# Move the later layer-norm applications from the Vector engine to the Scalar engine, with Pool preparing the scale and bias

A Trainium2 kernel in raw Bass, reviewed for correctness before it was run.

## The reference

~~~python
import numpy as np
import jax
import jax.numpy as jnp
def _softmax(x, axis=-1):
    return jax.nn.softmax(x, axis=axis)
def _gelu(x):
    return jax.nn.gelu(x, approximate=True)
def _silu(x):
    return jax.nn.silu(x)
def _sigmoid(x):
    return jax.nn.sigmoid(x)
def _layernorm(x, axis=-1, eps=1e-05):
    m = jnp.mean(x, axis=axis, keepdims=True)
    v = jnp.var(x, axis=axis, keepdims=True)
    return (x - m) / jnp.sqrt(v + eps)
def _scatter_add(tgt, idx, src, axis=0):
    return tgt.at[idx].add(src)
def _segment_sum(src, seg, n):
    return jax.ops.segment_sum(src, seg, n)
kernel_name = 'mk_hybrid_d1_jaxref_r8_ac2b22'
def setup_inputs(seed: int=0):
    np.random.seed(seed)
    _w = jnp.asarray
    def _L0_attn_a_setup():
        import jax, jax.numpy as jnp
        import numpy as np
        DIM = 128
        DIM_HEADS = 128
        HEADS = 8
        DHEAD = DIM_HEADS // HEADS
        EPS = 1e-06
        def _l2norm(t, axis=-1):
            n = jnp.sqrt(jnp.sum(t * t, axis=axis, keepdims=True))
            return t / jnp.maximum(n, 1e-12)
        key = jax.random.key(seed)
        k1, k2, k3 = jax.random.split(key, 3)
        x = jax.random.normal(k1, (8, 512, DIM), dtype=jnp.float32)
        norm_weight = jnp.ones((DIM,), dtype=jnp.float32)
        w_qkv = jax.random.normal(k2, (3 * DIM_HEADS, DIM), dtype=jnp.float32) * (1.0 / np.sqrt(DIM))
        temperature = jnp.zeros((HEADS, 1, 1), dtype=jnp.float32)
        w_out = jax.random.normal(k3, (DIM, DIM_HEADS), dtype=jnp.float32) * (1.0 / np.sqrt(DIM_HEADS))
        return {'x': x, 'norm_weight': norm_weight, 'w_qkv': w_qkv, 'temperature': temperature, 'w_out': w_out}
    _L0_attn_a_in = _L0_attn_a_setup()
    def _L0_attn_b_setup():
        import jax, jax.numpy as jnp
        import numpy as np
        SPS_AMPLIFY = 1.5
        SPS_DAMPEN = 0.3
        SPS_DEEP_QUESTION = 0.1
        SPS_EXCLAIM = 0.85
        SPS_QUESTION = 0.25
        SPS_SUPER_EXCLAIM = 0.95
        B, S, D = (4, 256, 128)
        NUM_HEADS = 16
        HEAD_DIM = D // NUM_HEADS
        SCALE = HEAD_DIM ** (-0.5)
        def sps_pro(x):
            xn = jax.nn.sigmoid(x)
            mult = jnp.where(xn > SPS_SUPER_EXCLAIM, 2.0, jnp.where(xn > SPS_EXCLAIM, SPS_AMPLIFY, jnp.where(xn < SPS_DEEP_QUESTION, 0.1, jnp.where(xn < SPS_QUESTION, SPS_DAMPEN, 1.0))))
            return x * mult
        key = jax.random.key(seed)
        k0, k1, k2, k3, k4 = jax.random.split(key, 5)
        s = 1.0 / np.sqrt(D)
        return {'x': jax.random.normal(k0, (B, S, D), dtype=jnp.float32), 'W_qkv': jax.random.uniform(k1, (D, 3 * D), dtype=jnp.float32, minval=-s, maxval=s), 'b_qkv': jax.random.uniform(k2, (3 * D,), dtype=jnp.float32, minval=-s, maxval=s), 'W_proj': jax.random.uniform(k3, (D, D), dtype=jnp.float32, minval=-s, maxval=s), 'b_proj': jax.random.uniform(k4, (D,), dtype=jnp.float32, minval=-s, maxval=s)}
    _L0_attn_b_in = _L0_attn_b_setup()
    def _L0_ffn_setup():
        import jax, jax.numpy as jnp
        import numpy as np
        B, S, H, E, I, MAX_K, A_HID = (2, 256, 128, 8, 336, 6, 50)
        key = jax.random.key(seed)
        ks = jax.random.split(key, 10)
        sc = 0.02
        return {'hidden_states': jax.random.normal(ks[0], (B, S, H), dtype=jnp.float32), 'router_w': jax.random.normal(ks[1], (E, H), dtype=jnp.float32) * sc, 'actor_w1': jax.random.normal(ks[2], (A_HID, H), dtype=jnp.float32) * sc, 'actor_b1': jnp.zeros((A_HID,), dtype=jnp.float32), 'actor_w2': jax.random.normal(ks[3], (MAX_K, A_HID), dtype=jnp.float32) * sc, 'actor_b2': jnp.zeros((MAX_K,), dtype=jnp.float32), 'gate_w': jax.random.normal(ks[4], (E, I, H), dtype=jnp.float32) * sc, 'up_w': jax.random.normal(ks[5], (E, I, H), dtype=jnp.float32) * sc, 'down_w': jax.random.normal(ks[6], (E, H, I), dtype=jnp.float32) * sc}
    _L0_ffn_in = _L0_ffn_setup()
    _d = {'L0_attn_a_x': _L0_attn_a_in['x'], 'L0_attn_a_norm_weight': _L0_attn_a_in['norm_weight'], 'L0_attn_a_w_qkv': _L0_attn_a_in['w_qkv'], 'L0_attn_a_temperature': _L0_attn_a_in['temperature'], 'L0_attn_a_w_out': _L0_attn_a_in['w_out'], 'L0_attn_b_W_qkv': _L0_attn_b_in['W_qkv'], 'L0_attn_b_b_qkv': _L0_attn_b_in['b_qkv'], 'L0_attn_b_W_proj': _L0_attn_b_in['W_proj'], 'L0_attn_b_b_proj': _L0_attn_b_in['b_proj'], 'L0_ffn_router_w': _L0_ffn_in['router_w'], 'L0_ffn_actor_w1': _L0_ffn_in['actor_w1'], 'L0_ffn_actor_b1': _L0_ffn_in['actor_b1'], 'L0_ffn_actor_w2': _L0_ffn_in['actor_w2'], 'L0_ffn_actor_b2': _L0_ffn_in['actor_b2'], 'L0_ffn_gate_w': _L0_ffn_in['gate_w'], 'L0_ffn_up_w': _L0_ffn_in['up_w'], 'L0_ffn_down_w': _L0_ffn_in['down_w']}
    _x0 = _d['L0_attn_a_x']
    _d['L0_attn_a_x'] = jax.random.normal(jax.random.fold_in(jax.random.key(seed), 1), (4, 512, 128), dtype=_x0.dtype)
    del _x0
    return _d
def reference(L0_attn_a_x, L0_attn_a_norm_weight, L0_attn_a_w_qkv, L0_attn_a_temperature, L0_attn_a_w_out, L0_attn_b_W_qkv, L0_attn_b_b_qkv, L0_attn_b_W_proj, L0_attn_b_b_proj, L0_ffn_router_w, L0_ffn_actor_w1, L0_ffn_actor_b1, L0_ffn_actor_w2, L0_ffn_actor_b2, L0_ffn_gate_w, L0_ffn_up_w, L0_ffn_down_w):
    def _L0_attn_a_ref(x, norm_weight, w_qkv, temperature, w_out):
        import jax, jax.numpy as jnp
        import numpy as np
        DIM = 128
        DIM_HEADS = 128
        HEADS = 8
        DHEAD = DIM_HEADS // HEADS
        EPS = 1e-06
        def _l2norm(t, axis=-1):
            n = jnp.sqrt(jnp.sum(t * t, axis=axis, keepdims=True))
            return t / jnp.maximum(n, 1e-12)
        b, n, _ = x.shape
        ms = jnp.mean(x * x, axis=-1, keepdims=True)
        xn = x * jax.lax.rsqrt(ms + EPS) * norm_weight
        qkv = jnp.einsum('bnc,oc->bno', xn, w_qkv)
        qkv = qkv.reshape(b, n, 3, HEADS, DHEAD).transpose(2, 0, 3, 4, 1)
        q, k, v = (qkv[0], qkv[1], qkv[2])
        q = _l2norm(q)
        k = _l2norm(k)
        q = q * jnp.exp(temperature)
        sim = jnp.einsum('bhin,bhjn->bhij', q, k)
        attn = jax.nn.softmax(sim, axis=-1)
        out = jnp.einsum('bhij,bhjn->bhin', attn, v)
        out = out.transpose(0, 3, 1, 2).reshape(b, n, HEADS * DHEAD)
        return jnp.einsum('bnc,oc->bno', out, w_out)
    def _L0_attn_b_ref(x, W_qkv, b_qkv, W_proj, b_proj):
        import jax, jax.numpy as jnp
        import numpy as np
        SPS_AMPLIFY = 1.5
        SPS_DAMPEN = 0.3
        SPS_DEEP_QUESTION = 0.1
        SPS_EXCLAIM = 0.85
        SPS_QUESTION = 0.25
        SPS_SUPER_EXCLAIM = 0.95
        B, S, D = (4, 256, 128)
        NUM_HEADS = 16
        HEAD_DIM = D // NUM_HEADS
        SCALE = HEAD_DIM ** (-0.5)
        def sps_pro(x):
            xn = jax.nn.sigmoid(x)
            mult = jnp.where(xn > SPS_SUPER_EXCLAIM, 2.0, jnp.where(xn > SPS_EXCLAIM, SPS_AMPLIFY, jnp.where(xn < SPS_DEEP_QUESTION, 0.1, jnp.where(xn < SPS_QUESTION, SPS_DAMPEN, 1.0))))
            return x * mult
        qkv = jnp.einsum('bsd,de->bse', x, W_qkv) + b_qkv
        q, k, v = jnp.split(qkv, 3, axis=-1)
        attn = jnp.einsum('bsd,btd->bst', q, k) * SCALE
        attn = sps_pro(attn)
        attn = jax.nn.softmax(attn, axis=-1)
        out = jnp.einsum('bst,btd->bsd', attn, v)
        out = jnp.einsum('bsd,de->bse', out, W_proj) + b_proj
        return out
    def _L0_ffn_ref(hidden_states, router_w, actor_w1, actor_b1, actor_w2, actor_b2, gate_w, up_w, down_w):
        import jax, jax.numpy as jnp
        import numpy as np
        B, S, H, E, I, MAX_K, A_HID = (2, 256, 128, 8, 336, 6, 50)
        probs = jax.nn.softmax(jnp.einsum('bsh,eh->bse', hidden_states, router_w).astype(jnp.float32), axis=-1)
        a_h = jax.nn.gelu(jnp.einsum('bsh,ah->bsa', hidden_states, actor_w1) + actor_b1)
        actor_logits = jnp.clip(jnp.einsum('bsa,ka->bsk', a_h, actor_w2) + actor_b2, -30.0, 30.0)
        sampled_k = jnp.argmax(actor_logits, axis=-1) + 1
        order = jnp.argsort(-probs, axis=-1)
        rank = jnp.argsort(order, axis=-1)
        mask = rank < sampled_k[..., None]
        scores = jnp.where(mask, probs, 0.0).astype(hidden_states.dtype)
        out = jnp.zeros_like(hidden_states)
        for e in range(E):
            g = jnp.einsum('bsh,ih->bsi', hidden_states, gate_w[e])
            u = jnp.einsum('bsh,ih->bsi', hidden_states, up_w[e])
            y = jnp.einsum('bsi,hi->bsh', jax.nn.silu(g) * u, down_w[e])
            out = out + scores[..., e:e + 1] * y
        return out
    x = L0_attn_a_x
    x = x + _L0_attn_a_ref(_layernorm(x, axis=-1), L0_attn_a_norm_weight, L0_attn_a_w_qkv, L0_attn_a_temperature, L0_attn_a_w_out)
    x = x + _L0_ffn_ref(_layernorm(x, axis=-1), L0_ffn_router_w, L0_ffn_actor_w1, L0_ffn_actor_b1, L0_ffn_actor_w2, L0_ffn_actor_b2, L0_ffn_gate_w, L0_ffn_up_w, L0_ffn_down_w)
    x = x + _L0_attn_b_ref(_layernorm(x, axis=-1), L0_attn_b_W_qkv, L0_attn_b_b_qkv, L0_attn_b_W_proj, L0_attn_b_b_proj)
    x = x + _L0_ffn_ref(_layernorm(x, axis=-1), L0_ffn_router_w, L0_ffn_actor_w1, L0_ffn_actor_b1, L0_ffn_actor_w2, L0_ffn_actor_b2, L0_ffn_gate_w, L0_ffn_up_w, L0_ffn_down_w)
    return x
_drawn_inputs = setup_inputs
def setup_inputs(seed=0):
    import zlib
    import numpy as np
    out = dict(_drawn_inputs(seed))
    spreads = {'L0_attn_a_norm_weight': (1.0, 0.2),
     'L0_attn_a_temperature': (0.0, 0.8),
     'L0_ffn_actor_b1': (0.0, 0.8),
     'L0_ffn_actor_b2': (0.0, 0.8)}
    factors = {'L0_ffn_router_w': 8.0,
     'L0_ffn_actor_w1': 8.0,
     'L0_ffn_actor_w2': 8.0,
     'L0_ffn_gate_w': 8.0,
     'L0_ffn_up_w': 8.0,
     'L0_ffn_down_w': 8.0}
    for name, (base, spread) in spreads.items():
        noise = np.random.default_rng([zlib.crc32(name.encode()), seed]).standard_normal(out[name].shape)
        drawn = base * np.exp(spread * noise) if base else spread * noise
        out[name] = jnp.asarray(drawn.astype(out[name].dtype))
    for name, factor in factors.items():
        out[name] = (out[name] * factor).astype(out[name].dtype)
    return out
~~~

## The kernel before

This version passed the check below.

Parts that the change does not touch are left out, as marked.

~~~python
from contextlib import ExitStack
import concourse.bass as bass
from concourse import mybir
F32 = mybir.dt.float32
F32R = mybir.dt.float32r
BF16 = mybir.dt.bfloat16
ALU = mybir.AluOpType
ACT = mybir.ActivationFunctionType
AX_X = mybir.AxisListType.X
P = 128
NB = 4
T = 512
NT = T // P
D = 128
H, DH = 8, 16
E, I, CH = 8, 336, 21
KMAX, AH = 6, 50
LN_EPS, RMS_EPS = 1e-5, 1e-6
B_SCALE = 8 ** -0.5 / 10
X10, X25, X85, X95 = (-2.1972245773362196, -1.0986122886681098, 1.7346010553881064, 2.9444389791664403)
NSL, NT2 = 2, 16
WCH = 3
WCOLS = WCH * P
NPIECES = 3 * CH // WCH
NEG = -1e30
C_QKV, C_OUT, C_BPROJ, C_ROUTER, C_BQKV, C_ACTOR = 0, 384, 512, 640, 648, 1032
C_ALL = C_ACTOR + P
PRELUDE = [("stats", "A", 0), ("warm", 0), ("xn", "A", 0), ("ag", 0), ("xT", "A", 0), ("ar", 0), ("wph", 0), ("wph", 1),
           ("warm", 1), ("asim", 0), ("ass", 0), ("wpl", 0), ("swh", 0), ("wv", 0), ("warm", 2), ("ascale", 0), ("asT", 0),
           ("amax", 0), ("warm", 3), ("aexp", 0), ("awo", 0), ("am", 0), ("stats", "A", 1), ("wpl", 1), ("am2", 0),
           ("y", 0), ("warm", 4), ("wp", 3), ("stats", "F", 0), ("xn", "A", 1), ("ag", 1), ("xn", "F", 0), ("wp", 4),
           ("xT", "F", 0), ("xT", "A", 1), ("warm", 5), ("xl", "F", 0), ("swl", 0)]
WARM = (12, 2, 4, 7, 10, 3)
TURNS = dict(xT=1, wv=1, ag=1, ar=1, asim=1, asT=1, am=1, am2=1, y=1, route=2, act=1, sbc=1, yT=1,
             bqk=1, bv=1, bs=1, bpT=1, bo=1, wbT=1, wvp=1, bvp=1)
FREED_BY = dict(asim="ascale", asT="amax", act="actk")
STAGES = dict(
    stats=(("dve", 1.35), ("pool", 1.5)), xn=(("dve", 1.9),), xT=(("pe", .45), ("act", .6)), xl=(("dve", .7),),
    ag=(("pe", .9), ("act", .3)), ar=(("pe", .45), ("act", .4), ("dve", .45)), asim=(("pe", .7),),
    ass=(("dve", .2), ("pool", .9)), ascale=(("dve", .5),), asT=(("pe", .12),), amax=(("dve", .7),),
    aexp=(("exp", .65),), awo=(("dve", .5),), am=(("pe", .25), ("act", .3)), am2=(("pe", .25), ("act", .3)),
    y=(("pe", .9), ("dve", .7)), wv=(("pe", .12), ("act", .3)), wbT=(("pe", .12), ("act", .3)),
    wvp=(("pe", .25), ("act", .6), ("dve", .5)), bvp=(("pe", .25), ("dve", .3)),
    route=(("pe", 1.6), ("act", 1.4), ("dve", .9)), rexp=(("exp", .25),), inner=(("pool", 1.3),), rsum=(("dve", 3.2),),
    rrank=(("dve", 2.1),), tanh=(("act", .65),), gelu=(("dve", .75),), act=(("pe", .9),),
    actk=(("dve", 2.2), ("pool", 1.1)), sbc=(("pe", .45), ("act", .6)), yc=(("act", .6),), yT=(("pe", .45), ("dve", .7)),
    bqk=(("pe", .7), ("act", 1.2)), bqkl=(("pool", 1.4),), bs=(("pe", .7), ("act", .6)), bsp=(("dve", 1.7),),
    bexp=(("exp", .85),), bv=(("pe", 1.35), ("dve", .7)), bpT=(("pe", .45), ("act", .6)), bo=(("pe", .9),),
    byx=(("dve", 2.2),), wp=(("act", .5), ("pool", 1.15)), wph=(("act", .5),), wpl=(("dve", .6),),
    swh=(("act", 1.1),), swl=(("dve", .9),), gate=(("pe", .7), ("silu", .6)), up=(("pe", .7),), uk=(("dve", .7),),
    um=(("pool", 1.35),), down=(("pe", .86),), warm=())
TABLE = 1.3
HOP = 0.1
PE_MARGIN, BANK_MARGIN = 0.5, 0.3
DVE_AHEAD, ACT_AHEAD, POOL_AHEAD = 2.6, 1.6, 1.5
A_FROM = (0, 0, 6, 26)
F_AHEAD = 24
def batch(s):
    return s[2] if s[0] in ("stats", "xn", "xT", "xl") else s[1]
def inputs(s):
    k, b = s[0], batch(s) if len(s) > 1 else 0
    if k in ("stats", "xn", "xT", "xl"):
        w = s[1]
        return {"stats": {"A": [], "F": [("y", b) if b < NB else ("byx", b - NB)], "B": [("yT", b)]}[w],
                "xn": [("stats", w, b)], "xT": [("xn", w, b)], "xl": [("xT", w, b)]}[k]
    if k == "bsp":
        return [("bsp", b, s[2], s[3] - 1)] if s[3] else [("bs", b, s[2])] + ([("bsp", b, s[2] - 1, 3)] if s[2] else [])
    if k == "bo":
        return [("bo", b, s[2] - 1)] if s[2] else [("bpT", b, NT - 1), ("bv", b)]
    if k == "bpT":
        return [("bpT", b, s[2] - 1)] if s[2] else [("bexp", b, i) for i in range(NT)]
    return {"ag": lambda: [("xn", "A", b)], "ar": lambda: [("ag", b)], "asim": lambda: [("ar", b)],
            "ass": lambda: [("asim", b)], "ascale": lambda: [("ass", b)], "asT": lambda: [("ascale", b)],
            "amax": lambda: [("asT", b)], "aexp": lambda: [("amax", b)], "awo": lambda: [("aexp", b)],
            "am": lambda: [("awo", b)], "am2": lambda: [("am", b)], "y": lambda: [("am2", b), ("xT", "A", b)],
            "route": lambda: [("xl", "F", b)], "rexp": lambda: [("route", b)],
            "inner": lambda: [("inner", b, 0)] if s[2] else [("route", b)], "rsum": lambda: [("rexp", b)],
            "rrank": lambda: [("rsum", b)], "tanh": lambda: [("inner", b, 1)], "gelu": lambda: [("tanh", b)],
            "act": lambda: [("gelu", b)], "actk": lambda: [("act", b), ("rrank", b)], "sbc": lambda: [("actk", b)],
            "yc": lambda: [("down", CH * (b + 1) - 1)], "yT": lambda: [("yc", b)],
            "bqk": lambda: [("xl", "B", b)] + ([("bqk", b, 0)] if s[2] else []),
            "bqkl": lambda: [("bqk", b, s[2])] + ([("bqkl", b, 0)] if s[2] else []),
            "bs": lambda: [("bs", b, s[2] - 1)] if s[2] else [("bqkl", b, 1)],
            "bexp": lambda: [("bsp", b, s[2], 3)] + ([("bexp", b, s[2] - 1)] if s[2] else []),
            "bv": lambda: [("xl", "B", b), ("wvp", 0)], "byx": lambda: [("bo", b, NT - 1), ("bvp", 0)],
            "wvp": lambda: [("wbT", 0)]}.get(k, lambda: [])()
def needs(s):
    k, b = s[0], batch(s) if len(s) > 1 else 0
    p = b - 1
    if k == "xT" and s[1] == "A":
        return [("y", b - 2), ("ag", b)]
    if k in ("xT", "xl") and s[1] == "B":
        return [("bv", p)]
    if k == "xT" and s[1] == "F" and b >= 2:
        return [("uk", CH * (b - 1) - 1)]
    return {"ag": [("ar", p)], "ar": [("asim", p)], "ass": [("ascale", p)], "ascale": [("asT", p), ("amax", p)],
            "amax": [("aexp", p)], "aexp": [("am", p)], "awo": [("am", p)], "am": [("am2", p)], "am2": [("y", p)],
            "bqk": [("bs", p, NT - 1)], "bs": [("bpT", p, NT - 1)], "bv": [("byx", p)], "bexp": [("byx", p)],
            "bpT": [("byx", p)], "route": [("act", p)], "rsum": [("actk", p)], "actk": [("sbc", p)],
            "sbc": [("um", CH * (b - 1) - 1)] if b >= 2 else []}.get(k, [])
def plan():
    last = CH * 2 * NB
    steps, fin, order = [], {}, {}
    free_after = []
    t = dict(pe=0.0, act=0.0, dve=0.0, pool=0.0)
    table = ["exp"]
    pe_end = {}
    def add(s):
        steps.append(s)
        at = max([fin[v] for v in inputs(s) if v in fin], default=0.0)
        if s[0] in ("gate", "up"):
            at = 0.0
        for e, cost in STAGES[s[0]]:
            if e in ("exp", "silu"):
                cost += TABLE * (table[0] != e)
                table[0] = e
                e = "act"
            if s[0] in ("gate", "up") and e == "pe":
                at = max([fin[v] for v in chunk_inputs(s)], default=0.0)
            at = max(at + HOP, t[e]) + cost
            t[e] = at
            if e == "pe":
                pe_end[s] = at
        fin[s] = at
        if s[0] == "stats":
            order[s[1:]] = len(order)
        if s[0] in TURNS and not (s[0] == "bo" and s[2]):
            by = s
            if s[0] == "xT" and s[1] != "A":
                by = ("xl",) + s[1:]
            if s[0] in FREED_BY:
                by = (FREED_BY[s[0]],) + s[1:]
            if s[0] == "bo":
                by = ("byx", s[1])
            free_after.extend([by] * TURNS[s[0]])
    def chunk_inputs(s):
        k = s[1]
        n, c = k // CH, k % CH
# ... lines 139 to 142 left out
        return first + [w for w in weights if w in fin] + ([("gate", k - 2)] if k >= 2 else [])
    def banks_free(s):
        if s[0] == "bo" and s[2]:
            return 0.0
        ends = [free_after[len(free_after) + i - 3] for i in range(TURNS.get(s[0], 0)) if len(free_after) + i >= 3]
        return max([fin.get(v, 1e9) for v in ends], default=0.0)
    def ready_at(s):
        before = [s[:1 + (s[0] in ("stats", "xn", "xT", "xl"))] + (batch(s) - 1,) + s[2 + (s[0] in ("stats", "xn", "xT", "xl")):]]
        if s[0] == "wp":
# ... lines 152 to 176 left out
    b_kinds += [("bpT", j) for j in range(NT)] + [("bo", i) for i in range(NT)] + [("byx",)]
    def thread(what, b, kinds):
        all_ = [(k[0], what, b) if k[0] in norm else (k[0], b) + k[1:] for k in kinds]
        return [s for s in all_ if s not in fin]
# ... lines 181 to 243 left out
def build(nc, x_d, small_d, gate_d, up_d, down_d, w2_d, cols_d, rows_d, out_d):
# ... lines 245 to 256 left out
    with ExitStack() as ctx:
        base = (nc.sbuf_base + 63) // 64 * 64
        cursor = [base]
        def sb(name, shape, dt=F32):
            size = 1
            for n in shape[1:]:
# ... lines 263 to 265 left out
            cursor[0] += size
            return t
        X = sb("X", [P, NB * NT, D])
        WGh, WGl = (sb(n, [P, CH, P], F32R) for n in ("WGh", "WGl"))
        WUh, WUl = (sb(n, [P, CH, P], F32R) for n in ("WUh", "WUl"))
        WD = sb("WD", [P, CH, P])
# ... lines 272 to 276 left out
        rows = sb("rows", [P, 272])
        bq = sb("bq", [P, 1])
        wbT, wvp = sb("wbT", [P, P]), sb("wvp", [P, P])
        etemp = sb("etemp", [P, 1])
        ones = sb("ones", [P, 1])
        hmask = sb("hmask", [P, P])
        nhalf = sb("nhalf", [P, NT])
        xhS, xlS = (sb(n, [P, T], F32R) for n in ("xhS", "xlS"))
        xhF = [sb(f"xhF{i}", [P, T], F32R) for i in range(2)]
        xlF = [sb(f"xlF{i}", [P, T], F32R) for i in range(2)]
        xns = [sb(f"xn{i}", [P, NT, D]) for i in range(2)]
        bst = sb("bst", [P, NT, 6])
        mvs = [sb(f"mv{i}", [P, NT, 2]) for i in range(2)]
        rstds = [sb(f"rstd{i}", [P, NT]) for i in range(2)]
        rts = [sb(f"rt{i}", [P, NT]) for i in range(2)]
        router = sb("router", [P, 2 * E], F32R)
        logits = sb("logits", [P, NT, E])
        pe_ = sb("pe_", [P, NT, E])
        pr = sb("pr", [P, NT, E])
        p4 = sb("p4", [P, 5, NT])
        gt = sb("gt", [P, NT, E, E], BF16)
        ge = sb("ge", [P, NT, E, E], BF16)
        tri = sb("tri", [P, E, E], BF16)
        rk = sb("rk", [P, NT, E])
        al_ = sb("al_", [P, NT, KMAX])
        av_ = sb("av_", [P, NT, KMAX])
        kidx = sb("kidx", [P, NT, KMAX])
        sx = sb("sx", [P, NT, E, P // E])
        xa, hq = (sb(n, [AH, T]) for n in ("xa", "hq"))
        YT = sb("YT", [P, T])
        sbc = [sb(f"sbc{i}", [P, T]) for i in range(2)]
# ... lines 308 to 315 left out
        mark = cursor[0]
        stage = [None if i % 3 == 2 else sb(f"stage{i}", [P, WCOLS]) for i in range(NPIECES)]
        end = cursor[0]
        cursor[0] = mark
# ... lines 320 to 324 left out
        PT = sb("PT", [P, NT, T])
# ... lines 326 to 331 left out
        bank = [ctx.enter_context(nc.psum_tensor(f"bank{i}", [P, 512], F32)) for i in range(8)]
        OACC = bank[7]
        def sem(name):
            return ctx.enter_context(nc.semaphore(name))
        x_loaded = [sem(f"x_loaded{b}") for b in range(NB)]
        qkv_loaded, small_loaded = sem("qkv_loaded"), sem("small_loaded")
        rows_loaded = sem("rows_loaded")
        stage_loaded = [sem(f"stage_loaded{i}") for i in range(NPIECES)]
        consts_ready = sem("consts_ready")
        pool_did = sem("pool_did")
        dve_did = sem("dve_did")
        etemp_ready = sem("etemp_ready")
        bq_ready = sem("bq_ready")
        wn_ready = sem("wn_ready")
        swh_ready, swl_ready = sem("swh_ready"), sem("swl_ready")
        wh_ready, wl_dve, wl_pool = sem("wh_ready"), sem("wl_dve"), sem("wl_pool")
        stats_ready, rstd_ready, xn_ready, xh_ready = (sem(n) for n in ("stats_ready", "rstd_ready", "xn_ready", "xh_ready"))
        m_full = [sem(f"m_full{i}") for i in range(3)]
        m_free = [sem(f"m_free{i}") for i in range(3)]
        gw_ready, sums_ready, norms_ready, simx_ready, aexp_done, ari_ready, wo_ready = (
            sem(n) for n in ("gw_ready", "sums_ready", "norms_ready", "simx_ready", "aexp_done", "ari_ready", "wo_ready"))
        exp8_ready, factor_ready, inner_ready, th_ready, g_ready, sx_ready = (
            sem(n) for n in ("exp8_ready", "factor_ready", "inner_ready", "th_ready", "g_ready", "sx_ready"))
        pr_ready, chosen_ready = sem("pr_ready"), sem("chosen_ready")
        pe_sub = sem("pe_sub")
        g_full, silu_done, u_full, t2_done, a_done = (sem(n) for n in ("g_full", "silu_done", "u_full", "t2_done", "a_done"))
        down_done, y_free = sem("down_done"), sem("y_free")
        qf_ready, qkl_ready = sem("qf_ready"), sem("qkl_ready")
        sp_ready, bexp_done = sem("sp_ready"), sem("bexp_done")
        mk_ready = sem("mk_ready")
        wvp_ready, wvph_ready, wvpl_ready = sem("wvp_ready"), sem("wvph_ready"), sem("wvpl_ready")
        stored = sem("stored")
        def m_bank(t):
            return bank[4 + t % 3]
        def wait_full(eng, t):
            eng.wait_ge(m_full[t % 3], t // 3 + 1)
        def wait_free(eng, t):
            eng.wait_ge(m_free[t % 3], t // 3 + 1)
        def n_free(t):
            return m_free[t % 3]
        def piece_of(j):
            hi, lo = ((WGh, WGl), (WUh, WUl))[j % 3]
            at = slice(j // 3 * WCOLS, j // 3 * WCOLS + WCOLS)
            return (w[:, :, :].rearrange("p c n -> p (c n)")[:, at] for w in (hi, lo))
        block = ctx.enter_context(nc.Block())
        @block.sync
        def _(sp):
            xv = x_d.rearrange("b (i p) c -> p b i c", p=P)
            sp.dma_start(X[:, 0:NT, :], xv[:, 0]).then_inc(x_loaded[0], 16)
            sp.dma_start(raw[:, 0:C_OUT], small_d[:, 0:C_OUT]).then_inc(qkv_loaded, 16)
            sp.dma_start(cols[:, :], cols_d).then_inc(qkv_loaded, 16)
            for j in range(2):
                sp.dma_start(stage[j][:, :], (gate_d, up_d)[j][:, 0:WCOLS]).then_inc(stage_loaded[j], 16)
            sp.dma_start(raw[:, C_OUT:C_ALL], small_d[:, C_OUT:C_ALL]).then_inc(small_loaded, 16)
# ... lines 386 to 388 left out
            for j in range(2, NPIECES):
# ... lines 390 to 392 left out
                if j in (8, 9):
                    b = j - 6
                    sp.dma_start(X[:, NT * b:NT * b + NT, :], xv[:, b]).then_inc(x_loaded[b], 16)
            for b in range(NB):
                wait_free(sp, turn_of["yT", NB + b])
                sp.dma_start(out_d.rearrange("b (i p) c -> p b i c", p=P)[:, b], X[:, NT * b:NT * b + NT, :])\
                  .then_inc(stored, 16)
            sp.wait_ge(stored, 16 * NB)
        @block.gpsimd
        def _(pool):
            did = [0]
            def chain(ins):
                did[0] += 1
                ins.then_inc(pool_did, 1)
                pool.wait_ge(pool_did, did[0])
            def head_mask():
                for e in range(H):
                    own = hmask[:, e * DH:e * DH + DH]
                    chain(pool.memset(own, 0.0))
                    chain(pool.affine_select(out=own, in_=own, compare_op=ALU.is_ge, fill=NEG, base=-e * DH,
                                             pattern=[[0, DH]], channel_multiplier=1))
                    r = pool.affine_select(out=own, in_=own, compare_op=ALU.is_ge, fill=NEG, base=e * DH + DH - 1,
                                           pattern=[[0, DH]], channel_multiplier=-1)
                r.then_inc(consts_ready, 1)
            chain(pool.memset(ident[:, :], 0.0))
            chain(pool.affine_select(out=ident[:, :], in_=ident[:, :], compare_op=ALU.not_equal, fill=1.0,
                                     base=0, pattern=[[-1, P]], channel_multiplier=1))
            pool.memset(ones[:, :], 1.0)
            pool.memset(nhalf[:, :], -0.5).then_inc(consts_ready, 1)
            for s in steps:
                kind = s[0]
                if kind == "stats":
                    _, what, b = s
                    seq = norm_no[what, b]
                    if seq == 0:
                        pool.wait_ge(consts_ready, 1)
                    pool.wait_ge(stats_ready, seq + 1)
                    mv, rt, rstd = mvs[seq % 2], rts[seq % 2], rstds[seq % 2]
                    if seq >= 2:
                        pool.wait_ge(xn_ready, seq - 1)
                    by, more = (1.0 + RMS_EPS, RMS_EPS * LN_EPS) if what == "A" else (1.0, LN_EPS)
                    chain(pool.tensor_scalar(rt[:, :], mv[:, :, 1], by, more, ALU.mult, ALU.add))
                    pool.tensor_tensor(rstd[:, :], rt[:, :], nhalf[:, :], ALU.pow).then_inc(rstd_ready, 1)
                    if seq == 0:
                        head_mask()
                if kind == "ass":
                    b = s[1]
                    pool.wait_ge(sums_ready, b + 1)
                    if b:
                        wait_free(pool, turn_of["asT", b - 1])
                    pool.tensor_tensor(rs[:, :], ss[:, :], nhalf[:, 0:2], ALU.pow).then_inc(norms_ready, 1)
                if kind == "bqkl":
                    _, b, j = s
                    wait_free(pool, turn_of["bqk", b, j])
                    full, hi, lo = ((qF, qh, ql), (kF, kh, kl))[j]
                    pool.tensor_tensor(lo[:, :], full[:, :], hi[:, :].bitcast(F32), ALU.subtract).then_inc(qkl_ready, 1)
                if kind == "actk":
                    n = s[1]
# ... lines 451 to 453 left out
                    pool.tensor_tensor(sx[:, :, :, :], rk[:, :, :].unsqueeze(3).to_broadcast([P, NT, E, P // E]),
                                       pr[:, :, :].unsqueeze(3).to_broadcast([P, NT, E, P // E]), ALU.mult).then_inc(sx_ready, 1)
                if kind == "inner" and s[2] == 0:
                    wait_free(pool, turn_of["route", s[1]] + 1)
                    pool.tensor_scalar(hq[:, :], hq[:, :], 0.044715, 1.0, ALU.mult, ALU.add).then_inc(factor_ready, 1)
                if kind == "inner" and s[2] == 1:
                    pool.wait_ge(factor_ready, s[1] + 1)
                    pool.tensor_tensor(hq[:, :], hq[:, :], xa[:, :], ALU.mult).then_inc(inner_ready, 1)
                if kind == "wp":
                    j = s[1]
                    pool.wait_ge(wh_ready, 2 * (j // 3) + j % 3 + 1)
                    hi, lo = piece_of(j)
                    pool.tensor_tensor(lo, stage[j][:, :], hi.bitcast(F32), ALU.subtract).then_inc(wl_pool, 1)
                if kind == "um":
                    k = s[1]
                    if k % CH == 0:
                        wait_free(pool, turn_of["sbc", k // CH])
                    pool.wait_ge(t2_done, k + 1)
                    pool.tensor_tensor(t2[k % NT2][:, :], t2[k % NT2][:, :], sbc[k // CH % 2][:, :], ALU.mult).then_inc(a_done, 1)
        @block.scalar
        def _(act):
            act.wait_ge(qkv_loaded, 32)
            act.activation(etemp[:, :], cols[:, 5:6], ACT.Exp).then_inc(etemp_ready, 1)
            for s in steps:
                kind = s[0]
                if kind == "xT":
                    _, what, b = s
                    t = turn_of[s]
                    wait_full(act, t)
                    if what == "A":
                        if b >= 2:
                            wait_full(act, turn_of["y", b - 2])
                        act.activation(xaT[b % 2][:, :], m_bank(t)[:, :], ACT.Copy).then_inc(n_free(t), 1)
                        continue
                    if what == "F" and b >= 2:
                        act.wait_ge(u_full, CH * (b - 1))
                    if what == "B" and b:
                        wait_full(act, turn_of["bv", b - 1])
                    dst = xhF[b % 2] if what == "F" else xhS
                    act.activation(dst[:, :], m_bank(t)[:, :], ACT.Copy).then_inc(xh_ready, 1)
                if kind == "wv":
# ... lines 495 to 532 left out
                if kind == "swh":
# ... lines 534 to 536 left out
                    act.activation(router[:, 0:E], raw[:, C_ROUTER:C_ROUTER + E], ACT.Copy).then_inc(swh_ready, 1)
                    act.activation(bq[:, :], cols[:, 1:2], ACT.Copy, scale=B_SCALE).then_inc(bq_ready, 1)
                if kind in ("wp", "wph") and s[1] % 3 != 2:
                    j = s[1]
# ... lines 541 to 555 left out
                if kind == "tanh":
                    n = s[1]
                    act.wait_ge(inner_ready, n + 1)
                    act.activation(hq[:, :], hq[:, :], ACT.Tanh, scale=0.7978845608028654).then_inc(th_ready, 1)
                if kind == "sbc":
                    n = s[1]
# ... lines 562 to 578 left out
                if kind == "bqk":
# ... lines 580 to 591 left out
                    else:
                        act.activation(full[:, :], m_bank(t)[:, :], ACT.Identity, bias=cols[:, 2:3]).then_inc(qf_ready, 1)
                    act.wait_ge(qf_ready, 2 * b + j + 1)
                    act.activation(hi[:, :], full[:, :], ACT.Copy).then_inc(n_free(t), 1)
# ... lines 596 to 625 left out
        def _(dve):
            did = [0]
            def chain(ins):
                did[0] += 1
                ins.then_inc(dve_did, 1)
# ... lines 631 to 635 left out
            for j in range(KMAX):
                r = dve.memset(kidx[:, :, j:j + 1], float(j + 1))
            chain(r)
            for s in steps:
                kind = s[0]
                if kind == "stats":
                    _, what, b = s
                    q = b % NB
                    seq = norm_no[what, b]
                    src = wrote[what, b]
                    if src is None:
                        dve.wait_ge(x_loaded[q], 16)
                    else:
                        wait_free(dve, turn_of[src])
                    mv = mvs[seq % 2]
                    if seq:
                        dve.wait_ge(stats_ready, seq)
                    for i in range(NT):
                        r = dve.bn_stats(bst[:, i, :], X[:, NT * q + i, :])
                    chain(r)
                    for i in range(NT):
                        r = dve.bn_aggr(mv[:, i, :], bst[:, i, :])
                    r.then_inc(stats_ready, 1)
                if kind == "xn":
                    _, what, b = s
                    q = b % NB
                    seq = norm_no[what, b]
                    mv, rstd, xn = mvs[seq % 2], rstds[seq % 2], xns[seq % 2]
                    if seq >= 2:
                        wait_full(dve, xT_turn[seq - 2])
                    dve.wait_ge(rstd_ready, seq + 1)
                    for i in range(NT):
                        r = dve.tensor_scalar(xn[:, i, :], X[:, NT * q + i, :], mv[:, i, 0:1], rstd[:, i:i + 1],
                                              ALU.subtract, ALU.mult)
                    r.then_inc(xn_ready, 1)
                    if seq == 0:
                        dve.wait_ge(qkv_loaded, 32)
                        dve.tensor_scalar(raw[:, 0:384], raw[:, 0:384], cols[:, 0:1], None, ALU.mult).then_inc(wn_ready, 1)
                if kind == "swl":
                    dve.wait_ge(swh_ready, 1)
                    dve.tensor_tensor(router[:, E:2 * E], raw[:, C_ROUTER:C_ROUTER + E], router[:, 0:E].bitcast(F32), ALU.subtract)
                    dve.tensor_tensor(SWl[:, 0:2 * P], raw[:, C_BQKV:C_BQKV + 2 * P], SWh[:, 0:2 * P].bitcast(F32), ALU.subtract)
                    dve.tensor_tensor(SWl[:, 3 * P:4 * P], raw[:, C_ACTOR:C_ALL], SWh[:, 3 * P:4 * P].bitcast(F32),
                                      ALU.subtract).then_inc(swl_ready, 1)
                if kind == "xl":
                    _, what, b = s
                    t = turn_of["xT", what, b]
                    dst, hi = (xlF[b % 2], xhF[b % 2]) if what == "F" else (xlS, xhS)
                    dve.wait_ge(xh_ready, split_no[what, b] + 1)
                    if what == "B" and b:
                        wait_full(dve, turn_of["bv", b - 1])
# ... lines 687 to 692 left out
                if kind == "ar":
# ... lines 694 to 700 left out
                    dve.tensor_tensor(qsq[:, :, :].rearrange("p r c -> p (r c)"), m_bank(t)[:, 0:2 * P],
                                      raw[:, C_QKV:C_QKV + 2 * P], ALU.mult).then_inc(n_free(t), 1)
                if kind == "ass":
                    b = s[1]
                    t = turn_of["asim", b]
                    wait_full(dve, t)
                    if b:
                        dve.wait_ge(norms_ready, b)
                    dve.tensor_scalar(ss[:, :], m_bank(t)[:, P:P + 2], 1e-24, None, ALU.max).then_inc(sums_ready, 1)
                if kind == "ascale":
                    b = s[1]
# ... lines 712 to 715 left out
                    dve.tensor_tensor(qn[:, :], rs[:, 1:2], etemp[:, 0:1], ALU.mult)
                    dve.tensor_scalar(simT[:, :], m_bank(t)[:, 0:P], rs[:, 0:1], None, ALU.mult).then_inc(n_free(t), 1)
                if kind == "amax":
                    b = s[1]
# ... lines 720 to 729 left out
                if kind == "awo":
# ... lines 731 to 737 left out
                    dve.wait_ge(ari_ready, b + 1)
                    dve.tensor_scalar(wo[:, :], raw[:, C_OUT:C_OUT + P], ari[:, 0:1], None, ALU.mult).then_inc(wo_ready, 1)
                if kind in ("y", "yT"):
                    t = turn_of[s]
# ... lines 742 to 774 left out
                if kind == "gelu":
                    n = s[1]
                    dve.wait_ge(th_ready, n + 1)
                    dve.scalar_tensor_tensor(hq[:, :], hq[:, :], 1.0, xa[:, :], ALU.add, ALU.mult).then_inc(g_ready, 1)
                if kind == "actk":
                    n = s[1]
# ... lines 781 to 785 left out
                    dve.scalar_tensor_tensor(al_[:, :, :], lg, 0.5,
                                             rows[:, 256:262].unsqueeze(1).to_broadcast([P, NT, KMAX]),
                                             ALU.mult, ALU.add).then_inc(n_free(t), 1)
                    wait_free(dve, t)
                    chain(dve.tensor_scalar(al_[:, :, :], al_[:, :, :], 30.0, -30.0, ALU.min, ALU.max))
# ... lines 791 to 797 left out
                if kind == "uk":
# ... lines 799 to 803 left out
                    dve.tensor_tensor(t2[k % NT2][:, :], bank[2 + k % 2][:, :], sl[k % NSL][:, :],
                                      ALU.mult).then_inc(t2_done, 1)
                if kind == "bv":
                    b = s[1]
# ... lines 808 to 821 left out
                if kind == "bsp":
# ... lines 823 to 834 left out
                    if part == 2:
                        dve.wait_ge(mk_ready, step_no + 2)
                        chain(dve.tensor_tensor(mk[0][:, :], mk[0][:, :], mk[2][:, :], ALU.add))
                        dve.scalar_tensor_tensor(x_, mk[0][:, :], 1.0, x_, ALU.add, ALU.mult).then_inc(mk_ready, 1)
                    if part == 3:
                        dve.wait_ge(mk_ready, step_no + 3)
# ... lines 841 to 844 left out
                if kind == "byx":
# ... lines 846 to 850 left out
                    for i in range(NT):
                        r = dve.scalar_tensor_tensor(bt[:, i, :], m_bank(t)[:, i * P:i * P + P], bri[:, i:i + 1],
                                                     rows[:, P:2 * P], ALU.mult, ALU.add)
                    chain(r)
                    xs = X[:, NT * b:NT * b + NT, :]
                    dve.tensor_tensor(xs, xs, bt[:, :, :], ALU.add).then_inc(n_free(t), 1)
        @block.tensor
        def _(pe):
            def turn(t):
                if t >= 3:
                    wait_free(pe, t - 3)
                return m_bank(t)
            def three(out, lh, ll, rh, rl, start=True, stop=True):
                pe.matmul(out, lh, rh, start=start, stop=False)
                pe.matmul(out, lh, rl, start=False, stop=False)
                return pe.matmul(out, ll, rh, start=False, stop=stop)
            def swide(c, n):
                return SWh[:, c - C_BQKV:c - C_BQKV + n], SWl[:, c - C_BQKV:c - C_BQKV + n]
            pe.wait_ge(consts_ready, 1)
            for s in steps:
                kind = s[0]
                if kind == "warm":
                    for _ in range(WARM[s[1]]):
                        pe.matmul(OACC[:, 0:P], ident[:, :], ident[:, :], start=True, stop=True)
                if kind == "xT":
                    _, what, b = s
                    t = turn_of[s]
                    pe.wait_ge(xn_ready, norm_no[what, b] + 1)
                    xn = xns[norm_no[what, b] % 2]
                    m = turn(t)
                    for i in range(NT):
                        r = pe.transpose(m[:, i * P:i * P + P], xn[:, i, :], ident[:, :])
                    r.then_inc(m_full[t % 3], 1)
                if kind == "wv":
                    t = turn_of[s]
                    pe.wait_ge(wn_ready, 1)
                    pe.transpose(turn(t)[:, 0:P], raw[:, C_QKV + 256:C_QKV + 384], ident[:, :]).then_inc(m_full[t % 3], 1)
                if kind == "ag":
                    b = s[1]
                    t = turn_of[s]
                    pe.wait_ge(xn_ready, norm_no["A", b] + 1)
                    xn = xns[norm_no["A", b] % 2]
                    m = turn(t)
                    for i in range(NT):
                        r = pe.matmul(m[:, 0:P], xn[:, i, :], xn[:, i, :], start=(i == 0), stop=(i == NT - 1))
                    r.then_inc(m_full[t % 3], 1)
                if kind == "ar":
                    b = s[1]
                    t = turn_of[s]
                    if b == 0:
                        pe.wait_ge(wn_ready, 1)
                    wait_free(pe, turn_of["ag", b])
                    pe.matmul(turn(t)[:, 0:2 * P], gram[:, :], raw[:, C_QKV:C_QKV + 2 * P], start=True, stop=True)\
                      .then_inc(m_full[t % 3], 1)
                if kind == "asim":
                    b = s[1]
# ... lines 907 to 931 left out
                if kind == "y":
                    b = s[1]
                    t = turn_of[s]
                    wait_free(pe, turn_of["am2", b])
                    wait_free(pe, turn_of["xT", "A", b])
                    m = turn(t)
                    for i in range(NT):
# ... lines 939 to 941 left out
                if kind == "route":
                    n = s[1]
                    t = turn_of[s]
                    if n == 0:
                        pe.wait_ge(swl_ready, 1)
                    wait_free(pe, turn_of["xT", "F", n])
                    xh, xl = xhF[n % 2], xlF[n % 2]
                    m = turn(t)
# ... lines 950 to 955 left out
                    wh, wl = swide(C_ACTOR, P)
                    three(m[:, :], wh, wl, xh[:, :], xl[:, :]).then_inc(m_full[(t + 1) % 3], 1)
                if kind == "act":
                    n = s[1]
# ... lines 960 to 975 left out
                if kind == "gate":
# ... lines 977 to 980 left out
                    if c == 0:
                        wait_free(pe, turn_of["xT", "F", n])
                    xh, xl = xhF[n % 2][:, :], xlF[n % 2][:, :]
                    if k >= 2:
                        pe.wait_ge(silu_done, k - 1)
                    three(bank[k % 2][:, :], WGh[:, c, :], WGl[:, c, :], xh, xl).then_inc(g_full, 1)
                if kind == "up":
                    k = s[1]
                    n, c = k // CH, k % CH
                    xh, xl = xhF[n % 2][:, :], xlF[n % 2][:, :]
                    if k >= 2:
                        pe.wait_ge(t2_done, k - 1)
                    three(bank[2 + k % 2][:, :], WUh[:, c, :], WUl[:, c, :], xh, xl).then_inc(u_full, 1)
                if kind == "down":
                    k = s[1]
# ... lines 996 to 1011 left out
                if kind == "bqk":
                    _, b, j = s
                    t = turn_of[s]
                    wait_free(pe, turn_of["xT", "B", b])
                    wh, wl = swide(C_BQKV + P * j, P)
                    three(turn(t)[:, :], wh, wl, xhS[:, :], xlS[:, :]).then_inc(m_full[t % 3], 1)
# ... lines 1018 to 1068 left out
def kernel(L0_attn_a_x, L0_attn_a_norm_weight, L0_attn_a_w_qkv, L0_attn_a_temperature, L0_attn_a_w_out,
# ... lines 1070 to 1091 left out
    row[256:262] = a(L0_ffn_actor_b2)
    def hidden_cols(w):
        return np.ascontiguousarray(a(w).reshape(E, CH, 16, D).transpose(3, 1, 0, 2).reshape(D, CH * P))
    arrays = {
# ... lines 1096 to 1105 left out
    args = [nc.dram_tensor(f"in_{n}", v.shape, F32, kind="ExternalInput").ap() for n, v in arrays.items()]
    args.append(nc.dram_tensor("out", arrays["x"].shape, F32, kind="ExternalOutput").ap())
# ... lines 1108 to 1111 left out
~~~

## The change

The Vector engine is relieved of every normalisation apply after the first three. From `DVE_NORMS` on, Pool computes `-mean * rstd` beside `rstd`, and the Scalar engine writes `xn` as `NT` Identity activations with per-partition scale and bias. A second semaphore, `xn_act`, carries completion for these norms, and `wait_xn` chooses the right one for PE and Pool. The planner's cost table follows the new engine assignment.

~~~diff
--- before.py
+++ after.py
@@ -34,9 +34,9 @@
 TURNS = dict(xT=1, wv=1, ag=1, ar=1, asim=1, asT=1, am=1, am2=1, y=1, route=2, act=1, sbc=1, yT=1,
              bqk=1, bv=1, bs=1, bpT=1, bo=1, wbT=1, wvp=1, bvp=1)
 FREED_BY = dict(asim="ascale", asT="amax", act="actk")
 STAGES = dict(
-    stats=(("dve", 1.35), ("pool", 1.5)), xn=(("dve", 1.9),), xT=(("pe", .45), ("act", .6)), xl=(("dve", .7),),
+    stats=(("dve", 1.35), ("pool", 2.0)), xn=(("act", 1.2),), xT=(("pe", .45), ("act", .6)), xl=(("dve", .7),),
     ag=(("pe", .9), ("act", .3)), ar=(("pe", .45), ("act", .4), ("dve", .45)), asim=(("pe", .7),),
     ass=(("dve", .2), ("pool", .9)), ascale=(("dve", .5),), asT=(("pe", .12),), amax=(("dve", .7),),
     aexp=(("exp", .65),), awo=(("dve", .5),), am=(("pe", .25), ("act", .3)), am2=(("pe", .25), ("act", .3)),
     y=(("pe", .9), ("dve", .7)), wv=(("pe", .12), ("act", .3)), wbT=(("pe", .12), ("act", .3)),
@@ -48,14 +48,17 @@
     bexp=(("exp", .85),), bv=(("pe", 1.35), ("dve", .7)), bpT=(("pe", .45), ("act", .6)), bo=(("pe", .9),),
     byx=(("dve", 2.2),), wp=(("act", .5), ("pool", 1.15)), wph=(("act", .5),), wpl=(("dve", .6),),
     swh=(("act", 1.1),), swl=(("dve", .9),), gate=(("pe", .7), ("silu", .6)), up=(("pe", .7),), uk=(("dve", .7),),
     um=(("pool", 1.35),), down=(("pe", .86),), warm=())
+DVE_NORMS = 3
 TABLE = 1.3
 HOP = 0.1
 PE_MARGIN, BANK_MARGIN = 0.5, 0.3
 DVE_AHEAD, ACT_AHEAD, POOL_AHEAD = 2.6, 1.6, 1.5
 A_FROM = (0, 0, 6, 26)
 F_AHEAD = 24
+def stages(s, order):
+    return (("dve", 1.3),) if s[0] == "xn" and order[s[1:]] < DVE_NORMS else STAGES[s[0]]
 def batch(s):
     return s[2] if s[0] in ("stats", "xn", "xT", "xl") else s[1]
 def inputs(s):
     k, b = s[0], batch(s) if len(s) > 1 else 0
@@ -109,9 +112,9 @@
         steps.append(s)
         at = max([fin[v] for v in inputs(s) if v in fin], default=0.0)
         if s[0] in ("gate", "up"):
             at = 0.0
-        for e, cost in STAGES[s[0]]:
+        for e, cost in stages(s, order):
             if e in ("exp", "silu"):
                 cost += TABLE * (table[0] != e)
                 table[0] = e
                 e = "act"
@@ -288,8 +291,10 @@
         bst = sb("bst", [P, NT, 6])
         mvs = [sb(f"mv{i}", [P, NT, 2]) for i in range(2)]
         rstds = [sb(f"rstd{i}", [P, NT]) for i in range(2)]
         rts = [sb(f"rt{i}", [P, NT]) for i in range(2)]
+        nms = [sb(f"nm{i}", [P, NT]) for i in range(2)]
+        nmrs = [sb(f"nmr{i}", [P, NT]) for i in range(2)]
         router = sb("router", [P, 2 * E], F32R)
         logits = sb("logits", [P, NT, E])
         pe_ = sb("pe_", [P, NT, E])
         pr = sb("pr", [P, NT, E])
@@ -345,8 +350,9 @@
         wn_ready = sem("wn_ready")
         swh_ready, swl_ready = sem("swh_ready"), sem("swl_ready")
         wh_ready, wl_dve, wl_pool = sem("wh_ready"), sem("wl_dve"), sem("wl_pool")
         stats_ready, rstd_ready, xn_ready, xh_ready = (sem(n) for n in ("stats_ready", "rstd_ready", "xn_ready", "xh_ready"))
+        xn_act = sem("xn_act")
         m_full = [sem(f"m_full{i}") for i in range(3)]
         m_free = [sem(f"m_free{i}") for i in range(3)]
         gw_ready, sums_ready, norms_ready, simx_ready, aexp_done, ari_ready, wo_ready = (
             sem(n) for n in ("gw_ready", "sums_ready", "norms_ready", "simx_ready", "aexp_done", "ari_ready", "wo_ready"))
@@ -366,8 +372,13 @@
         def wait_full(eng, t):
             eng.wait_ge(m_full[t % 3], t // 3 + 1)
         def wait_free(eng, t):
             eng.wait_ge(m_free[t % 3], t // 3 + 1)
+        def wait_xn(eng, seq):
+            if seq < DVE_NORMS:
+                eng.wait_ge(xn_ready, seq + 1)
+            else:
+                eng.wait_ge(xn_act, seq - DVE_NORMS + 1)
         def n_free(t):
             return m_free[t % 3]
         def piece_of(j):
             hi, lo = ((WGh, WGl), (WUh, WUl))[j % 3]
@@ -428,12 +439,18 @@
                         pool.wait_ge(consts_ready, 1)
                     pool.wait_ge(stats_ready, seq + 1)
                     mv, rt, rstd = mvs[seq % 2], rts[seq % 2], rstds[seq % 2]
                     if seq >= 2:
-                        pool.wait_ge(xn_ready, seq - 1)
+                        wait_xn(pool, seq - 2)
                     by, more = (1.0 + RMS_EPS, RMS_EPS * LN_EPS) if what == "A" else (1.0, LN_EPS)
                     chain(pool.tensor_scalar(rt[:, :], mv[:, :, 1], by, more, ALU.mult, ALU.add))
-                    pool.tensor_tensor(rstd[:, :], rt[:, :], nhalf[:, :], ALU.pow).then_inc(rstd_ready, 1)
+                    r = pool.tensor_tensor(rstd[:, :], rt[:, :], nhalf[:, :], ALU.pow)
+                    if seq >= DVE_NORMS:
+                        nm, nmr = nms[seq % 2], nmrs[seq % 2]
+                        pool.tensor_scalar(nm[:, :], mv[:, :, 0], -1.0, None, ALU.mult)
+                        chain(r)
+                        r = pool.tensor_tensor(nmr[:, :], nm[:, :], rstd[:, :], ALU.mult)
+                    r.then_inc(rstd_ready, 1)
                     if seq == 0:
                         head_mask()
                 if kind == "ass":
                     b = s[1]
@@ -475,8 +492,17 @@
             act.wait_ge(qkv_loaded, 32)
             act.activation(etemp[:, :], cols[:, 5:6], ACT.Exp).then_inc(etemp_ready, 1)
             for s in steps:
                 kind = s[0]
+                if kind == "xn" and norm_no[s[1:]] >= DVE_NORMS:
+                    _, what, b = s
+                    seq = norm_no[what, b]
+                    wait_full(act, xT_turn[seq - 2])
+                    act.wait_ge(rstd_ready, seq + 1)
+                    for i in range(NT):
+                        r = act.activation(xns[seq % 2][:, i, :], X[:, NT * (b % NB) + i, :], ACT.Identity,
+                                           bias=nmrs[seq % 2][:, i:i + 1], scale=rstds[seq % 2][:, i:i + 1])
+                    r.then_inc(xn_act, 1)
                 if kind == "xT":
                     _, what, b = s
                     t = turn_of[s]
                     wait_full(act, t)
@@ -649,15 +675,17 @@
                         wait_free(dve, turn_of[src])
                     mv = mvs[seq % 2]
                     if seq:
                         dve.wait_ge(stats_ready, seq)
+                    if seq >= 2:
+                        dve.wait_ge(rstd_ready, seq - 1)
                     for i in range(NT):
                         r = dve.bn_stats(bst[:, i, :], X[:, NT * q + i, :])
                     chain(r)
                     for i in range(NT):
                         r = dve.bn_aggr(mv[:, i, :], bst[:, i, :])
                     r.then_inc(stats_ready, 1)
-                if kind == "xn":
+                if kind == "xn" and norm_no[s[1:]] < DVE_NORMS:
                     _, what, b = s
                     q = b % NB
                     seq = norm_no[what, b]
                     mv, rstd, xn = mvs[seq % 2], rstds[seq % 2], xns[seq % 2]
@@ -874,9 +902,9 @@
                         pe.matmul(OACC[:, 0:P], ident[:, :], ident[:, :], start=True, stop=True)
                 if kind == "xT":
                     _, what, b = s
                     t = turn_of[s]
-                    pe.wait_ge(xn_ready, norm_no[what, b] + 1)
+                    wait_xn(pe, norm_no[what, b])
                     xn = xns[norm_no[what, b] % 2]
                     m = turn(t)
                     for i in range(NT):
                         r = pe.transpose(m[:, i * P:i * P + P], xn[:, i, :], ident[:, :])
@@ -887,9 +915,9 @@
                     pe.transpose(turn(t)[:, 0:P], raw[:, C_QKV + 256:C_QKV + 384], ident[:, :]).then_inc(m_full[t % 3], 1)
                 if kind == "ag":
                     b = s[1]
                     t = turn_of[s]
-                    pe.wait_ge(xn_ready, norm_no["A", b] + 1)
+                    wait_xn(pe, norm_no["A", b])
                     xn = xns[norm_no["A", b] % 2]
                     m = turn(t)
                     for i in range(NT):
                         r = pe.matmul(m[:, 0:P], xn[:, i, :], xn[:, i, :], start=(i == 0), stop=(i == NT - 1))
~~~

## The check

The check is the build for the chip, then a run in the instruction-level simulator with its race detector on. The run must end, and the outputs must be finite and agree with the reference within bounds. The ways it can end:

A. it passes
B. a data race: two accesses to the same memory (SBUF, PSUM or DRAM) that nothing orders, a PSUM bank conflict among them
C. a semaphore race: a wait that different increments can meet, or an increment or clear that is not ordered with a wait and can change what the wait sees
D. deadlock or hang: instructions wait on each other for ever, whether the build finds the cycle, the simulator stops, or the run times out
E. NaN or inf turns up in an output or on the way
F. wrong values: finite, but they differ from the reference by more than the check allows
G. a read of memory that was never written or still holds another tile's data, or an access out of bounds
H. the build refuses the kernel: no space, an operand or instruction that the hardware rules do not allow, or a check of the builder such as low-precision accumulation
I. the chip stops the program with an error

## The review, before the run

**Pool's new chain (least trusted).** For `seq >= 3` Pool issues four instructions:
- `rt`, which is chained.
- `r = pool.tensor_tensor(rstd..., ALU.pow)`.
- `pool.tensor_scalar(nm[:, :], mv[:, :, 0], -1.0, None, ALU.mult)`.
- `nmr = nm * rstd`, issued after `chain(r)`.

When `chain(r)` runs, `r` is still the pow. The increment of `pool_did` therefore sits on the pow, which was issued before `nm`.

Suppose the chained `rt` brings `pool_did` to n. The pow brings it to n+1, and the wait before `nmr` is for n+1. That wait orders `rstd` before `nmr`. It says nothing about `nm`, which increments no semaphore and comes later than the instruction waited on. The read of `nm` in `nmr` is a same-engine read-after-write with only program order behind it.

Everywhere else visible, this kernel puts a wait on such a pair, on Pool too. `rt` to pow is chained. `inner` waits on Pool's own `factor_ready`. The first pow waits on Pool's own `consts_ready` for `nhalf`.

On silicon, the Trainium skill's "GPSIMD Engine Reference" confines the stale-read danger to partitions that a different core wrote. This elementwise pair might therefore be harmless there. A detector that asks for a semaphore edge would still report it, at the first such norm, `seq` 3. Issuing `nm` before the pow, or chaining `nm`, would close it.

**`mv`.** DVE rewrites `mvs[seq % 2]`, whose Pool readers belong to `seq - 2`. DVE no longer waits on `rstd_ready` in the later applies, and the new `dve.wait_ge(rstd_ready, seq - 1)` replaces that. At `seq` 5 it needs 4 increments, the fourth being on `nmr` of norm 3, which is later than both reads of `mv`. Safe.

**`rstd` and `nmr`.** Pool rewrites them after `wait_xn(pool, seq - 2)`. At `seq` 5 that is `xn_act >= 1`, the end of ACT's norm 3. At `seq` 3 and 4 it is `xn_ready >= 2` and 3, which DVE reaches. Safe.

**`xns`.** ACT waits for `xT_turn[seq - 2]`. For an A norm, `ag` also reads the buffer, but `needs` puts `ag` before `xT` on PE. The DVE-to-ACT change of writer at norms 3 and 4 is ordered through PE. Safe.

**`X`.** ACT's read follows DVE's residual write or the DMA through `stats_ready` and then `rstd_ready`. The next residual write waits on a PE result issued after PE's `wait_xn`. Safe.

**Counts.** `xn_ready` stops at 3, and every visible wait on it now goes through `wait_xn`. `xn_act` has one incrementing engine, with target `seq - 2` for norm `seq`. `rstd_ready` still gets one increment per norm. No semaphore race found.

**Deadlock.** The new waits name earlier norms or this norm's own stats. DVE already waited for the transpose two norms back, so the planner had to honour that order. The plan is rebuilt with new costs, and some planner lines are not shown, which leaves a small risk. `stages` looks up `order` only for `xn`, after its stats step was added. The prelude supplies norms 0 to 2, matching `DVE_NORMS`.

**Build.** Four `[P, 4]` fp32 tiles and one semaphore are small additions. The strided `mv[:, :, 0]` has the same form as the existing `mv[:, :, 1]` operand. Scale and bias are fp32 `[P, 1]` columns.

**Numerics.** `x * rstd - mean * rstd` differs from `(x - mean) * rstd` by about fp32 rounding. Only a near-tie in routing or a threshold could amplify that. Every element of `nm`, `nmr` and `xn` is written before use, provided `nm` is taken in program order.

Chances: A 0.23, B 0.66, C 0.01, D 0.04, E 0.01, F 0.02, G 0.01, H 0.01, I 0.01.

Forecast: B.

## The result

The version failed with a data race.

~~~text
RaceCondition: Single-core race (core 0)
READ(nm1_85) without proper synchronization with prior op WRITE(nm1_85) which is Pool instruction #58, but this READ is only synchronized with Pool instructions through #57.
Prior Instruction I-349 :  PL TensorScalarPtr out=[dt.float32@nm1_85_set:[[4, 128], [1, 4]]] in=[dt.float32@mv1_79_set:[[8, 128], [2, 4]], -1] op0=AluOpType.mult reverse0=False op1=AluOpType.bypass reverse1=False apply_transpose=False is_tensor_scalar_addr=False is_scalar_tensor_tensor=False is_tensor_tensor_scan=False negate_second_output=False 
Current Instruction I-351 :  PL TensorTensor wait:S[pool_did]>=23 out=[dt.float32@nmr1_87_set:[[4, 128], [1, 4]]] in=[dt.float32@nm1_85_set:[[4, 128], [1, 4]], dt.float32@rstd1_81_set:[[4, 128], [1, 4]]] op=AluOpType.mult  update:S[rstd_ready]++1
~~~

## The repair

A later version passed the same check. Against the failing version:

~~~diff
--- before.py
+++ after.py
@@ -436,25 +436,25 @@
                     _, what, b = s
                     seq = norm_no[what, b]
                     if seq == 0:
                         pool.wait_ge(consts_ready, 1)
                     pool.wait_ge(stats_ready, seq + 1)
                     mv, rt, rstd = mvs[seq % 2], rts[seq % 2], rstds[seq % 2]
                     if seq >= 2:
                         wait_xn(pool, seq - 2)
                     by, more = (1.0 + RMS_EPS, RMS_EPS * LN_EPS) if what == "A" else (1.0, LN_EPS)
+                    if seq >= DVE_NORMS:
+                        pool.tensor_scalar(nms[seq % 2][:, :], mv[:, :, 0], -1.0, None, ALU.mult)
                     chain(pool.tensor_scalar(rt[:, :], mv[:, :, 1], by, more, ALU.mult, ALU.add))
                     r = pool.tensor_tensor(rstd[:, :], rt[:, :], nhalf[:, :], ALU.pow)
                     if seq >= DVE_NORMS:
-                        nm, nmr = nms[seq % 2], nmrs[seq % 2]
-                        pool.tensor_scalar(nm[:, :], mv[:, :, 0], -1.0, None, ALU.mult)
                         chain(r)
-                        r = pool.tensor_tensor(nmr[:, :], nm[:, :], rstd[:, :], ALU.mult)
+                        r = pool.tensor_tensor(nmrs[seq % 2][:, :], nms[seq % 2][:, :], rstd[:, :], ALU.mult)
                     r.then_inc(rstd_ready, 1)
                     if seq == 0:
                         head_mask()
                 if kind == "ass":
                     b = s[1]
                     pool.wait_ge(sums_ready, b + 1)
                     if b:
                         wait_free(pool, turn_of["asT", b - 1])
                     pool.tensor_tensor(rs[:, :], ss[:, :], nhalf[:, 0:2], ALU.pow).then_inc(norms_ready, 1)
~~~

## Which parts matter

Each of these was run through the same check:

- only the part of the repair at lines 445 to 445 (from `chain(pool.tensor_scalar(rt[:, :], mv[:, :, 1], by, more, ALU.mult, AL`) of the failing version: failed with a data race, as before
- only the part of the repair at lines 448 to 451 (from `nm, nmr = nms[seq % 2], nmrs[seq % 2]`) of the failing version: read memory that it had not written, or went out of bounds ("RuntimeError: Attempt to read data for sbuf tensor nm1_85 (id: 42) accessed memory that's uninitialized")

## Why

**The fault.** For norms from `DVE_NORMS` on, Pool issues four instructions in this order: the chained `rt`; the pow into `rstd`, kept in `r`; the new `pool.tensor_scalar(nm[:, :], mv[:, :, 0], -1.0, None, ALU.mult)`; and, after `chain(r)`, `r = pool.tensor_tensor(nmr[:, :], nm[:, :], rstd[:, :], ALU.mult)`.

`chain` attaches the increment to the instruction it is given and then waits for the running count. At `chain(r)`, `r` is still the pow, which stands one instruction ahead of the `nm` write. The wait therefore covers Pool work through the pow. The write of `nm` comes after the pow and increments nothing, so no wait covers it. `nmr` then reads `nm` with only program order behind it.

**How the message arises.** The wait value in the report can be counted from the printed code as `pool_did` increments (three lines of Pool's `actk` branch are left out, and the count fits without any from them):
- `ident` gives 2.
- The `rt` of norm 0 gives 1, making 3.
- `head_mask` gives two chained instructions for each of 8 heads, making 19.
- The `rt` of norms 1, 2 and 3 gives 3, making 22.
- `chain(r)` on norm 3's pow makes 23.

The reading instruction carries `wait:S[pool_did]>=23`, so the report matches norm 3, the first norm that takes the new branch. Norm 3 uses `nms[3 % 2]`, which is `nm1`. The tool places the write at Pool instruction #58 and the read's synchronisation at "Pool instructions through #57". By code order #57 is the pow.

**What the repair does.** It issues the `nm` write ahead of the chained `rt`. The wait for `rt`'s increment, and later the wait for the pow's, are then waits on instructions issued after the `nm` write. The detector counts each of these waits as covering Pool's compute instructions through the awaited one, so `nmr` is ordered after both of its inputs. A semaphore wait on later Pool work now stands between the write and the read; the check is not merely silenced.

The early write opens no new hazard. It follows `stats_ready` and `wait_xn(pool, seq - 2)`. It still precedes the `rstd_ready` increment on which DVE's rewrite of `mv` depends.

**What the partial runs decide.**
- Adding the early write alone still raced. The old write was still in place, after the pow and before the read.
- Removing the late write alone left `nm1` never written, and the simulator refused the read as uninitialised.

The fix is therefore the move, and both of its halves are needed. Dropping the `nm, nmr = ...` line and indexing `nms` and `nmrs` inline is spelling that follows from the move. `chain(r)` is the same before and after. It is still needed in form, because it orders `rstd` before `nmr`.

**Not settled.** Chaining the `nm` write in its old place, or moving it only as far as between `rt` and the pow, should also give a covering wait. Neither was run. The failing run shows one report, but the repaired version passes the whole check, so no second fault that this check detects remained in the change.

## On a chip

Probably only the checker objects, though no chip run is shown. The Trainium skill's "GPSIMD Engine Reference" says consecutive Pool instructions are no barrier between Q7 cores, and that stale reads occur on partitions a different core wrote; here `nm` is written and read on the same partitions, so each core would read its own data. The page does not expressly promise that a same-core read straight after a write is safe, so some doubt remains.

## The review in hindsight

The review forecast B and named the exact pair. The deciding step was asking which instruction `r` named at `chain(r)`: "The increment of `pool_did` therefore sits on the pow, which was issued before `nm`." It then compared this with how the kernel treats other Pool read-after-write pairs, and it placed the first report at `seq` 3, which the `pool_did` count of 23 and the tensor `nm1` bear out.

It worked with a symbolic n where the count of 23 could have been taken from the printed code, apart from three left-out lines of Pool's `actk` branch, but nothing depended on that. Its first suggested cure, issuing `nm` before the pow, is in line with the passing repair, which goes one step further and puts it before `rt`. Its closing of `mv`, `rstd`, `xns` and the semaphore counts is consistent with the repaired version passing with those lines unchanged.

## What to carry to other kernels

When an instruction is slipped between a producer and the call that attaches its semaphore increment, check which instruction carries the increment: on a compute engine the detector takes a wait as covering that engine's work up to that one, and not what is issued later. Do not carry this to DMAs: the completion of a later DMA that runs on fewer DMA engines than an earlier one does not show that the earlier one has landed. For an instruction with two inputs, find a covering wait for each input separately, even when both producers are on the same engine. One cure, which passed here, is to issue the unsynchronised producer earlier, ahead of an instruction on the same compute engine that is already waited for. The move must take the old write away as well as add the new one.
